# A change to a kernel

A Trainium2 kernel in raw Bass. Each change is traced through the code before it is run; then its result is given, and at the end why.

## The inputs

From the reference program:

~~~python
kernel_name = 'mk_cond_resid_d2_seqx_r2_710a6b'
~~~

The reference program's inputs, by name, type and shape:

~~~text
x: float32 [8, 512, 512]
cond_1024: float32 [8, 512]
mask_Bx1x1xS_ff0: float32 [8, 1, 1, 512]
L0_cond_c_attn_w: float32 [512, 1536]
L0_cond_c_attn_b: float32 [1536]
L0_cond_c_proj_w: float32 [512, 512]
L0_cond_c_proj_b: float32 [512]
L0_cond_uk_w: float32 [512, 512]
L0_cond_uk_b: float32 [512]
L0_cond_uv_w: float32 [512, 512]
L0_cond_uv_b: float32 [512]
L1_cond_Wx: float32 [512, 512]
L1_cond_Wh: float32 [512, 512]
L1_cond_b: float32 [512]
~~~

## The kernel

This version passes the check below. Parts that the changes do not touch are left out, as marked.

~~~python
from contextlib import ExitStack
import concourse.bass as bass
from concourse import mybir
P = 128
Q = 32
B = 8
S = 512
D = 512
H = 16
DH = D // H
C = D // P
HC = H // C
BLOCKS = S // P
PAIRS = B // 2
TRIPS = BLOCKS * PAIRS
UNITS = 2 * H
HEADS = TRIPS * UNITS
GROUPS = HEADS // HC
STEPS = S // (BLOCKS * PAIRS)
HALF = STEPS // 2
OUTS = S // HALF
SCALE = DH ** -0.5
ROOT = DH ** 0.5
BANK = 512
GROUP = 4
FIRST = (BLOCKS - 1) * P
PROBS = 4
TURNED = 6
TILES = 2
VTILES = 3
TURN_LAG = 4
PV_LAG = 10
F32 = mybir.dt.float32
F32R = mybir.dt.float32r
ALU = mybir.AluOpType
ACT = mybir.ActivationFunctionType
AX = mybir.AxisListType
WEIGHT_LOADS = 16 * 2
SETUP_LOADS = 16 * 11
LAGS = {
    "DVE": {"xsplit": 0.7, "q": 0.7, "k": 0.7, "v": 0.2, "imgscore": 0.2, "score": 0.2, "turn": 0.2, "imgprob": 0.0,
            "total": 0.5, "norm": 0.2, "attnlow": 0.9, "proj": 0.2, "step": 0.1, "hist": 0.8},
    "ACT": {"xsplit": 0.0, "q": 0.2, "k": 0.2, "score": 0.8, "turn": 0.2, "imgprob": 0.2, "imgturn": 0.2,
            "rowturn": 0.2, "norm": 0.6, "step": 0.5, "out": 0.2},
    "POOL": {"mskload": 0.9, "mskscale": 1.0, "vstore": 1.0, "out": 1.0, "q": 1.3, "k": 1.3},
    "SP": {"xload": 0.8, "vimgload": 0.9, "kqload": 1.4, "vload": 0.5},
}
DENSE_KINDS = ("q", "k", "v", "imgscore", "imgturn", "rowturn", "proj", "out")
def block_of(g):
    return g // PAIRS
def main_order():
    out, seen, loads = [], set(), [("kqload", group, 0, 0.0) for group in range(TILES)]
    loads += [("vload", group, 0, 0.0) for group in range(VTILES)]
    def emit(events):
        for event in events:
            out.append(event)
            seen.add(event[:3])
            for load in list(loads):
                trip, k = divmod(load[1], 8)
                if (("k", trip, k % C) if load[0] == "kqload" else ("vstore", trip, k // C)) in seen:
                    out.append(load)
                    loads.remove(load)
    def chunk(g, c):
        return [("q", g, c, 1.5), ("k", g, c, 1.5), ("imgscore", g, c, 0.5)]
    def values(g, e):
        return [("v", g, e, 2.7), ("vstore", g, e, 0.0)]
    def begin(g):
        return [("xsplit", g, k, 0.0) for k in range(2)]
    def finish(g):
        return ([("proj", g, c, 1.5) for c in range(C)] + [("xload", g + 2, 0, 0.0)] * (g + 2 < TRIPS)
                + [("finished", g, 0, 0.0)])
    emit([("xload", 0, 0, 0.0), ("xload", 1, 0, 0.0), ("mskload", 0, 0, 0.0), ("mskload", 0, 1, 0.0), ("mskscale", 0, 0, 0.0), ("mskscale", 0, 1, 0.0),
          ("vimgload", 0, 0, 0.0)] + begin(0) + chunk(0, 0) + chunk(0, 1) + chunk(0, 2))
    side, until = [], 0
    for u in range(HEADS + 2 * H):
        g, h = divmod(u, UNITS)
        block, h2 = divmod(u, H)
        if h == 0 and g < TRIPS:
            side, until = values(g, 0) + chunk(g, 3) + values(g, 1), 9
        if h == 10:
            side, until = [], UNITS - 1
            if 0 < g <= TRIPS:
                side += finish(g - 1)
            if g + 1 < TRIPS:
                at = max(len(side) - 1, 0)
                side[at:at] = begin(g + 1)
                side += chunk(g + 1, 0) + chunk(g + 1, 1) + chunk(g + 1, 2)
        if h2 == 8 and 0 < block <= 2 * TRIPS:
            emit([("norm", block - 1, 0, 0.9)])
            if block < 2 * TRIPS:
                emit([("vimgload", block // 2, block % 2, 0.0)])
        if h2 == 9 and 0 < block <= 2 * TRIPS:
            emit([("attnlow", block - 1, 0, 0.0)])
            if block + 1 < 2 * TRIPS:
                emit([("mskscale", (block + 1) // 2, (block + 1) % 2, 0.0)])
        if u >= PV_LAG and (u - PV_LAG) % HC == 0 and u - PV_LAG < HEADS:
            v = (u - PV_LAG) // HC
            if v + VTILES < GROUPS:
                loads.append(("vload", v + VTILES, 0, 0.0))
            emit([("pv", v, 0, 0.1 + 0.213 * (block_of(v // 8) + 1))])
        if TURN_LAG <= u < HEADS + TURN_LAG:
            v = u - TURN_LAG
            emit([("turn", v, 0, 0.05 + 0.11 * (block_of(v // UNITS) + 1))])
        if u < HEADS:
            if u % HC == HC - 1 and u // HC + TILES < GROUPS:
                loads.append(("kqload", u // HC + TILES, 0, 0.0))
            emit([("score", u, 0, max(0.11, 0.053 * (block_of(g) + 1)) + 0.1)])
            if h2 == 15 and block + 2 < 2 * TRIPS:
                emit([("mskload", (block + 2) // 2, block % 2, 0.0)])
        if 0 < block <= 2 * TRIPS:
            emit({1: [("imgprob", block - 1, 0, 0.0)], 2: [("total", block - 1, 0, 0.0)],
                  4: [("imgturn", block - 1, 0, 0.15)], 5: [("rowturn", block - 1, 0, 0.5)]}.get(h2, []))
        take = len(side) if g >= TRIPS or h >= until else -(-len(side) // (until + 1 - h))
        emit(side[:take])
        side = side[take:]
    return out
def order():
    main = main_order()
    begins = {g: n for n, (kind, g, i, _) in enumerate(main) if (kind, i) == ("proj", 0)}
    ends = {g: n for n, (kind, g, i, _) in enumerate(main) if kind == "finished"}
    place = {}
    for b in range(BLOCKS - 1):
        first, last = ends[(b + 1) * PAIRS - 1] + 1, begins[(b + 2) * PAIRS - 1]
        whole = sum(w for *_, w in main[first:last])
        done, n = 0.0, 0
        for at in range(first, last):
            done += main[at][3]
            while n < P and (done >= whole * (n + 0.5) / P
                             or at + 1 == begins.get((b + 1) * PAIRS + n // STEPS)):
                place.setdefault(at, []).append(b * P + n)
                n += 1
        assert n == P
    plan = {name: [] for name in ("PE", "DVE", "ACT", "POOL", "SP")}
    clock = 0.0
    def put(kind, g, i, w):
        nonlocal clock
        plan["PE"].append((len(plan["PE"]), kind, g, i))
        clock += w
        for name, lags in LAGS.items():
            if kind in lags or (name, kind, g) == ("ACT", "xsteps", 0):
                plan[name].append((clock + lags.get(kind, 0.0), kind, g, i))
    def step(t):
        if t % GROUP == 0 and t < FIRST:
            put("xsteps", t // GROUP, 0, 0.9)
        put("step", t, 0, 1.05)
        if t % GROUP == GROUP - 1:
            put("hist", t // GROUP, 0, 0.0)
        if t >= FIRST and t // GROUP + 1 < S // GROUP:
            put("xpart", t // GROUP + 1, t % GROUP, 0.2)
        if t % HALF == 2 and t > HALF:
            put("out", t // HALF - 1, 0, 0.5)
    for at, (kind, g, i, w) in enumerate(main):
        put(kind, g, i, w)
        for t in place.get(at, []):
            step(t)
    for c in range(C):
        put("xpart", FIRST // GROUP, c, 0.2)
    for t in range(FIRST, S):
        step(t)
        clock += 0.7
    put("out", OUTS - 1, 0, 0.5)
    return {name: [event[1:] for event in sorted(plan[name], key=lambda event: event[0])] for name in plan}
def attention_recurrence(nc, x, cond, mask, w_qkv, b_qk, b_v, w_proj, b_proj, uk_w, uk_b, uv_w, uv_b,
                         w_x, w_h, b_h, ident_in, causal_in, headmask_in, out):
    ORDER = order()
    JOB, DONE, uses, turn = {}, {}, [0, 0, 0], 0
    for kind, g, i in ORDER["PE"]:
        if kind in DENSE_KINDS:
            n = turn % (2 if ("xsteps", 0, 0) in JOB else 3)
            JOB[kind, g, i] = n, uses[n]
            uses[n] += 1
            turn += 1
            DONE[kind, g, i] = turn
        elif (kind, g) == ("xsteps", 0):
            JOB[kind, g, i] = 2, uses[2]
    with ExitStack() as ctx:
        def sb(name, shape, dt=F32):
            return ctx.enter_context(nc.sbuf_tensor(name, shape, dt))
        def sem(name):
            return ctx.enter_context(nc.semaphore(name))
        wqkv_hi = sb("wqkv_hi", [P, C, 3 * D], F32R)
        wqkv_lo = sb("wqkv_lo", [P, C, 3 * D], F32R)
        wproj_hi = sb("wproj_hi", [P, C, D], F32R)
        wproj_lo = sb("wproj_lo", [P, C, D], F32R)
        wx = sb("wx", [P, C, D])
# ... lines 186 to 188 left out
        bproj = sb("bproj", [P, C])
        bx = sb("bx", [P, C])
        ukb = sb("ukb", [P, C])
        ident = sb("ident", [P, P])
        causal = sb("causal", [P, P])
        xin = sb("xin", [P, 2, C, 2 * P])
        xT_hi = sb("xT_hi", [P, C, 2 * P], F32R)
        xT_lo = sb("xT_lo", [P, C, 2 * P], F32R)
        qs_hi = sb("qs_hi", [P, 2, 2 * P], F32R)
        qs_lo = sb("qs_lo", [P, 2, 2 * P], F32R)
        ks_hi = sb("ks_hi", [P, 2, 2 * P], F32R)
        ks_lo = sb("ks_lo", [P, 2, 2 * P], F32R)
        kq_tiles = sb("kq", [P, TILES, HC * (P + S)], F32R)
        vbuf = sb("vbuf", [P, 2 * D + VTILES * BLOCKS * P])
        msk = sb("msk", [P, 2, S])
        kimg = sb("kimg", [P, C, B, HC])
        kimgx = sb("kimgx", [P, C, B, 2 * HC], F32R)
        vimg = sb("vimg", [H, D])
        probs = sb("probs", [P, PROBS, S])
        probsT = sb("probsT", [P, TURNED, S])
        nmax = sb("nmax", [P, 2, H])
        nimg = sb("nimg", [P, 2, 2, H])
        rowsum = sb("rowsum", [P, 2, H])
        dimg = sb("dimg", [P, 2, H])
        pimg = sb("pimg", [P, 2, H])
# ... lines 214 to 216 left out
        attnT_hi = sb("attnT_hi", [P, C, 2 * P], F32R)
        attnT_lo = sb("attnT_lo", [P, C, 2 * P], F32R)
        x1T = sb("x1T", [P, C, 2 * P])
        spread = sb("spread", [P, 2, D])
        x1 = sb("x1", [P, C, 2 * P * PAIRS])
        pre = sb("pre", [P, C, Q])
        states = sb("states", [P, 4 * (P + 1) + 4])
# ... lines 224 to 226 left out
        dense = [ctx.enter_context(nc.psum_tensor(f"dense{i}", [P, BANK], F32)) for i in range(2)]
        scores = [ctx.enter_context(nc.psum_tensor(f"scores{i}", [P, BANK], F32)) for i in range(2)]
        turned = [ctx.enter_context(nc.psum_tensor(f"turned{i}", [P, BANK], F32)) for i in range(2)]
        pv = ctx.enter_context(nc.psum_tensor("pv", [P, BANK], F32))
        rec = ctx.enter_context(nc.psum_tensor("rec", [P, BANK], F32))
# ... lines 232 to 256 left out
        kq_dram = nc.dram_tensor("kq_dram", [3, PAIRS, P, C, 2, P + S], F32, kind="Internal").ap()
        v_dram = nc.dram_tensor("v_dram", [B, S, D], F32, kind="Internal").ap()
        vimg_dram = nc.dram_tensor("vimg_dram", [B, H, D], F32, kind="Internal").ap()
# ... lines 260 to 270 left out
        image_ready = sem("image_ready")
        kimg_ready = sem("kimg_ready")
        x_loaded = [[sem(f"x_loaded{i}_{k}") for k in range(2)] for i in range(2)]
        msk_loaded = [sem(f"msk_loaded{e}") for e in range(2)]
        vimg_loaded = sem("vimg_loaded")
        vimg_stored = sem("vimg_stored")
        mask_scaled = sem("mask_scaled")
        mask_ready = sem("mask_ready")
        q_high = sem("q_high")
        k_high = sem("k_high")
        q_stored = [sem(f"q_stored{i}") for i in range(2)]
        k_stored = [sem(f"k_stored{i}") for i in range(2)]
        tile_loaded = [sem(f"tile_loaded{i}") for i in range(TILES)]
        v_stored = [sem(f"v_stored{e}") for e in range(2)]
        v_loaded = [sem(f"v_loaded{i}") for i in range(VTILES)]
        dense_ready = sem("dense_ready")
        dense_copied = [sem(f"dense_copied{i}") for i in range(3)]
        scores_ready = sem("scores_ready")
        shifted_ready = sem("shifted_ready")
        probs_ready = sem("probs_ready")
        turned_ready = sem("turned_ready")
        turned_copied = [sem(f"turned_copied{i}") for i in range(2)]
        pv_done = sem("pv_done")
        dimg_ready = sem("dimg_ready")
        pimg_ready = sem("pimg_ready")
# ... lines 296 to 299 left out
        attn_ready = sem("attn_ready")
        attn_high = sem("attn_high")
        attn_split = sem("attn_split")
# ... lines 303 to 313 left out
        def folded(ap):
            return ap.rearrange("p (j f c) -> p f j c", j=C, f=C)
        def bank(kind, g, i):
            return banks[JOB[kind, g, i][0]]
        def copied(kind, g, i):
            return dense_copied[JOB[kind, g, i][0]]
        def wait_bank(eng, kind, g, i):
            n, before = JOB[kind, g, i]
            if before:
                eng.wait_ge(dense_copied[n], before)
        def wait_dense(eng, kind, g, i):
            eng.wait_ge(dense_ready, DONE[kind, g, i])
        def wait_copied(eng, kind, g, i):
            n, before = JOB[kind, g, i]
            eng.wait_ge(dense_copied[n], before + 1)
        def heads_tile(group):
            n = P + P * (block_of(group // 8) + 1)
            return kq_tiles[:, group % TILES, 0:HC * n].rearrange("p (j n) -> p j n", j=HC)
        def rec_bank(k):
            return scores[0] if k >= FIRST // GROUP and k % 2 == 0 else rec
        def state_tile(t):
            s = t % GROUP
            at = P * s if s < GROUP - 1 else P * s + GROUP
            return states[:, at:at + P].rearrange("p (f q) -> p f q", f=C)
        def state_cells(t):
            return state_tile(t).rearrange("p f (b z) -> p f b z", z=GROUP)[:, :, :, (t + 1) % GROUP]
        def x1_cells(g, f, e):
            p, r = divmod(g, PAIRS)
            if p % 2 == 0:
                return x1[:, f, :].rearrange("p (m b s) -> p b m s", b=B, s=GROUP)[:, 2 * r + e]
            return x1[:, f, :].rearrange("p (b s m) -> p b m s", b=B, s=GROUP)[:, 2 * r + e]
        def x1_group(k):
            b, m = divmod(k, P // GROUP)
            if b % 2 == 0:
                return x1[:, :, B * GROUP * m:B * GROUP * (m + 1)]
            return x1[:].rearrange("p f (n m) -> p f n m", m=P // GROUP)[:, :, :, m]
        def split_product(out, hi, lo, moving_hi, moving_lo, first, last):
            pe = nc.tensor
            pe.matmul(out, hi, moving_hi, start=first, stop=False)
            pe.matmul(out, hi, moving_lo, start=False, stop=False)
            return pe.matmul(out, lo, moving_hi, start=False, stop=last)
        def halves(e):
            return [(slice(None), slice(C // 2 * k, C // 2 * (k + 1)), slice(P * e, P * e + P)) for k in range(2)]
        block = ctx.enter_context(nc.Block())
        @block.sync
        def _(sp):
            for tile, a in ((ident[:], ident_in), (cond_sb, cond), (ukb[:], uk_b), (headmask, headmask_in),
                            (bv[:], uv_b.rearrange("(a n) -> a n", a=1).broadcast_to([P, D])),
                            (bqk[:], b_qk), (bproj[:], b_proj), (bx[:], b_h), (causal[:], causal_in),
                            (uk_raw, uk_w), (uv_raw, uv_w)):
                sp.dma_start(tile, a).then_inc(setup_loaded, 16)
            for i in range(2 * C):
                f, half = divmod(i, 2)
                sp.dma_start(raw_qkv[i], w_qkv[:, f, W2 * half:W2 * (half + 1)]).then_inc(qkv_loaded[i], 16)
            sp.wait_ge(setup_turned, 2 * C)
            for c in range(C):
                sp.dma_start(raw_proj[c], w_proj[:, c, :]).then_inc(proj_loaded, 16)
            for kind, g, i in ORDER["SP"]:
                p, r = divmod(g, PAIRS)
                if kind == "xload":
                    if g > 1:
                        wait_copied(sp, "proj", g - 2, C - 2)
                        wait_copied(sp, "proj", g - 2, C - 1)
                    for k in range(2):
                        sp.dma_start(xin[:, g % 2, 2 * k:2 * k + 2, :], x[g, :, 2 * k:2 * k + 2, :]
                                     ).then_inc(x_loaded[g % 2][k], 16)
                elif kind == "vimgload":
                    if (g, i) == (0, 0):
                        sp.wait_ge(vimg_stored, 16)
                    else:
                        sp.wait_ge(attn_summed, 2 * g + i)
                    sp.dma_start(vimg[:], vimg_dram[2 * r + i, :, :]).then_inc(vimg_loaded, 16)
                elif kind == "kqload":
                    trip, k = divmod(g, 8)
                    p, r = divmod(trip, PAIRS)
                    e, c = divmod(k, C)
                    sp.wait_ge(q_stored[c % 2], 48 * (2 * trip + c // 2 + 1))
                    sp.wait_ge(k_stored[c % 2], 48 * (2 * trip + c // 2 + 1))
                    if g >= TILES:
                        sp.wait_ge(scores_ready, HC * (g - TILES + 1))
                    for part in range(3):
                        sp.dma_start(heads_tile(g)[Q * part:Q * part + Q].bitcast(F32),
                                     kq_dram[part, r, :, c, e, 0:P + P * (p + 1)]
                                     .rearrange("(j d) t -> d j t", d=Q)).then_inc(tile_loaded[g % TILES], 16)
                elif kind == "vload":
                    trip, k = divmod(g, 8)
                    p, r = divmod(trip, PAIRS)
                    e, c = divmod(k, C)
                    sp.wait_ge(v_stored[e], 16 * (trip + 1))
                    if g >= VTILES:
                        sp.wait_ge(pv_done, g - VTILES + 1)
                    sp.dma_start(vtile[g % VTILES][:, 0:p + 1, :],
                                 v_dram[2 * r + e, 0:P * (p + 1), P * c:P * c + P]
                                 .rearrange("(n q) d -> q n d", q=P)).then_inc(v_loaded[g % VTILES], 16)
        @block.gpsimd
        def _(pool):
# ... lines 410 to 415 left out
            for kind, g, i in ORDER["POOL"]:
                p, r = divmod(g, PAIRS)
                if kind == "mskload":
                    if g == 0:
                        pool.wait_ge(low_ready, 2 * C)
                    else:
                        pool.wait_ge(shifted_ready, UNITS * (g - 1) + H * (i + 1))
                    pool.dma_start(msk[:, i, 0:P * (p + 1)], mask[2 * r + i, 0, 0:1, 0:P * (p + 1)]
                                   .broadcast_to([P, P * (p + 1)])).then_inc(msk_loaded[i], 16)
# ... lines 425 to 431 left out
                elif kind in ("q", "k"):
                    wait_copied(pool, kind, g, i)
                    if kind == "q":
                        parts, at, stored = (qs_hi, qs_hi, qs_lo), 0, q_stored
                    else:
                        parts, at, stored = (ks_hi, ks_lo, ks_hi), P * (p + 1), k_stored
                    for part, src in enumerate(parts):
                        pool.dma_start(kq_dram[part, r, :, i, :, at:at + P],
                                     src[:, i % 2, :].bitcast(F32).rearrange("p (e t) -> p e t", e=2)
                                     ).then_inc(stored[i % 2], 16)
                elif kind == "vstore":
                    wait_copied(pool, "v", g, i)
                    pool.dma_start(v_dram[2 * r + i, P * p:P * p + P, :], vnew[:, i, :]).then_inc(v_stored[i], 16)
# ... lines 445 to 448 left out
            for e in range(2):
                pool.wait_ge(v_stored[e], 16 * TRIPS)
            pool.wait_ge(vimg_stored, 16)
        @block.scalar
        def _(act):
# ... lines 454 to 461 left out
            def set_bias(k):
                if k == FIRST // GROUP:
                    act.wait_ge(shifted_ready, HEADS)
                act.copy(rec_bank(k)[:, 0:P], bxrows).then_inc(bias_set, 1)
            act.wait_ge(bx_turned, 1)
            for kind, g, i in ORDER["ACT"]:
                p, r = divmod(g, PAIRS)
                if kind == "xsplit":
                    act.wait_ge(x_loaded[g % 2][i], 16 * (g // 2 + 1))
                    if g:
                        wait_dense(act, "v", g - 1, 1)
                    act.copy(xT_hi[:, 2 * i:2 * i + 2, :], xin[:, g % 2, 2 * i:2 * i + 2, :]).then_inc(xT_high, 1)
                elif kind in ("q", "k"):
                    wait_dense(act, kind, g, i)
                    n = 2 * g + i // 2
                    if kind == "q":
                        hi, t, stored, high = qs_hi, 0, q_stored, q_high
                        if g or i > 1:
                            wait_dense(act, "imgscore", *((g, i - 2) if i > 1 else (g - 1, i + 2)))
                    else:
                        hi, t, stored, high = ks_hi, 1, k_stored, k_high
                    if n:
                        act.wait_ge(stored[i % 2], 48 * n)
                    act.activation(hi[:, i % 2, :], bank(kind, g, i)[:, 0:2 * P], ACT.Identity,
                                   bias=bqk[:, t, i:i + 1]).then_inc(high, 1)
                elif kind == "score":
                    trip, u = divmod(g, UNITS)
                    n = P * (block_of(trip) + 1)
                    e, h = divmod(u, H)
                    act.wait_ge(shifted_ready, g + 1)
                    act.activation(probs[:, g % PROBS, 0:n], probs[:, g % PROBS, 0:n], ACT.Exp, scale=-1.0,
                                   bias=nmax[:, e, h:h + 1], accum_out=rowsum[:, e, h:h + 1]).then_inc(probs_ready, 1)
                elif kind == "turn" and g % 2:
                    n = P * (block_of(g // UNITS) + 1)
                    act.wait_ge(turned_ready, g + 1)
# ... lines 497 to 503 left out
                elif kind == "imgturn":
                    wait_dense(act, kind, g, 0)
                    if g:
                        act.wait_ge(attn_summed, g)
                    act.copy(pimgT[:], bank(kind, g, 0)[0:H, 0:P]).then_inc(copied(kind, g, 0), 1)
                elif kind == "rowturn":
                    wait_dense(act, kind, g, 0)
                    act.copy(spread[:, 1, :], bank(kind, g, 0)[:, :]).then_inc(copied(kind, g, 0), 1)
                elif kind == "norm":
                    for k, mine in enumerate(halves(g % 2)):
                        act.wait_ge(attn_ready, 2 * g + k + 1)
                        act.copy(attnT_hi[mine], x1T[mine]).then_inc(attn_high, 1)
                elif kind == "xsteps":
                    act.wait_ge(bank_marked, 1)
# ... lines 518 to 536 left out
        def _(dve):
            def split_qkv(i):
                f, half = divmod(i, 2)
                part = slice(W2 * half, W2 * (half + 1))
                dve.wait_ge(high_ready, i + 1)
                dve.tensor_tensor(wqkv_lo[:, f, part], raw_qkv[i], wqkv_hi[:, f, part].bitcast(F32), ALU.subtract
                                  ).then_inc(low_ready, 1)
# ... lines 544 to 585 left out
            for kind, g, i in ORDER["DVE"]:
# ... lines 587 to 611 left out
                elif kind == "score":
                    trip, u = divmod(g, UNITS)
                    n = P * (block_of(trip) + 1)
                    e, h = divmod(u, H)
                    dve.wait_ge(scores_ready, g + 1)
                    if g >= PROBS:
                        dve.wait_ge(turned_ready, g - PROBS + 1)
                    if h == 0:
                        dve.wait_ge(mask_ready, 2 * trip + e + 1)
                    if h % HC == 0:
                        wait_copied(dve, "imgscore", trip, h // HC)
                    dve.tensor_tensor_reduce(out=probs[:, g % PROBS, 0:n], in0=scores[g % 2][:, 0:n],
                                             in1=msk[:, e, 0:n], scale=-SCALE, scalar=nimg[:, trip % 2, e, h:h + 1],
                                             op0=ALU.add, op1=ALU.min, accum_out=nmax[:, e, h:h + 1]
                                             ).then_inc(shifted_ready, 1)
                elif kind == "turn" and g % 2 == 0:
                    n = P * (block_of(g // UNITS) + 1)
                    dve.wait_ge(turned_ready, g + 1)
                    if g >= TURNED:
# ... lines 631 to 647 left out
                elif kind == "norm":
                    dve.wait_ge(attn_summed, g + 1)
                    wait_copied(dve, "rowturn", g, 0)
                    for mine in halves(g % 2):
                        chunks = mine[1]
                        dve.tensor_tensor(x1T[mine], pv[:, :].rearrange("p (c q) -> p c q", c=C)[:, chunks, :],
                                          rbc[:, chunks, :], ALU.mult).then_inc(attn_ready, 1)
                elif kind == "attnlow":
                    for k, mine in enumerate(halves(g % 2)):
                        dve.wait_ge(attn_high, 2 * g + k + 1)
                        dve.tensor_tensor(attnT_lo[mine], x1T[mine], attnT_hi[mine].bitcast(F32),
                                          ALU.subtract).then_inc(attn_split, 1)
                elif kind == "proj":
                    wait_dense(dve, kind, g, i)
                    if i == 0 and g >= PAIRS:
                        dve.wait_ge(hist_kept, STEPS // GROUP * (g - PAIRS + 1))
                    for e in range(2):
                        mine = slice(P * e, P * e + P)
                        last = dve.scalar_tensor_tensor(
                            out=x1_cells(g, i, e), in0=bank(kind, g, i)[:, mine].rearrange("p (m s) -> p m s", s=GROUP),
                            scalar=bproj[:, i:i + 1], in1=xin[:, g % 2, i, mine].rearrange("p (m s) -> p m s", s=GROUP),
                            op0=ALU.add, op1=ALU.add)
                    last.then_inc(copied(kind, g, i), 1)
# ... lines 671 to 673 left out
                elif kind == "hist":
                    dve.wait_ge(h_ready, GROUP * (g + 1) + 1)
                    o, at = divmod(GROUP * g, HALF)
                    if at == 0 and o > 1:
                        wait_dense(dve, "out", o - 2, 0)
                    dve.tensor_tensor(hist[:, o % 2, :, :, at:at + GROUP], diagonal,
                                      x1_group(g).rearrange("p f (b s) -> p f b s", s=GROUP), ALU.add
                                      ).then_inc(hist_kept, 1)
        @block.tensor
        def _(pe):
            pe.wait_ge(setup_loaded, SETUP_LOADS)
            for e, (raw, banks) in enumerate(((uk_raw, scores + turned), (uv_raw, dense + [pv, scores[1]]))):
                for f in range(C):
                    if (e, f) == (1, C - 1):
# ... lines 688 to 699 left out
                                     start=f == 0, stop=f == C - 1)
            last.then_inc(setup_product, 1)
            pe.wait_ge(setup_copied, 2 * C + 2)
            for f in range(C):
                last = pe.matmul(turned[0][:, :], rbc[:, f, :], image_w[1][:, f, :],
                                 start=f == 0, stop=f == C - 1)
            last.then_inc(setup_product, 1)
            pe.wait_ge(image_ready, 2)
            pe.wait_ge(kimg_ready, HC + 3)
            pe.wait_ge(h_ready, 1)
            pe.wait_ge(zeroed, 2)
            for kind, g, i in ORDER["PE"]:
                if kind in DENSE_KINDS:
                    wait_bank(pe, kind, g, i)
                    d = bank(kind, g, i)
                if kind in ("q", "k"):
                    if (kind, g, i) == ("q", 0, 0):
                        pe.wait_ge(low_ready, 2 * C)
                    w0 = D * (kind == "k") + P * i
                    for f in range(C):
                        if kind == "q" and i == 0 and f % 2 == 0:
                            pe.wait_ge(xT_low, 2 * g + f // 2 + 1)
                        last = split_product(d[:, 0:2 * P], wqkv_hi[:, f, w0:w0 + P], wqkv_lo[:, f, w0:w0 + P],
                                             xT_hi[:, f, :], xT_lo[:, f, :], f == 0, f == C - 1)
                    last.then_inc(dense_ready, 1)
                elif kind == "v":
                    mine = slice(P * i, P * i + P)
                    for f in range(C):
                        last = split_product(d[:, :], xT_hi[:, f, mine], xT_lo[:, f, mine],
                                             wqkv_hi[:, f, 2 * D:3 * D], wqkv_lo[:, f, 2 * D:3 * D],
                                             f == 0, f == C - 1)
                    last.then_inc(dense_ready, 1)
                elif kind == "imgscore":
                    wait_copied(pe, "q", g, i)
                    r = g % PAIRS
                    for e in range(2):
                        at, mine = 2 * HC * e, slice(P * e, P * e + P)
                        pe.matmul(d[:, at:at + 2 * HC], qs_hi[:, i % 2, mine], kimgx[:, i, 2 * r + e, :],
                                  start=True, stop=False)
                        last = pe.matmul(d[:, at:at + HC], qs_lo[:, i % 2, mine], kimgx[:, i, 2 * r + e, 0:HC],
                                         start=False, stop=True)
                    last.then_inc(dense_ready, 1)
                elif kind == "score":
                    trip, u = divmod(g, UNITS)
                    n = P * (block_of(trip) + 1)
                    group, j = divmod(g, HC)
                    if j == 0:
                        pe.wait_ge(tile_loaded[group % TILES], 48 * (group // TILES + 1))
                    if g > 1:
                        pe.wait_ge(shifted_ready, g - 1)
                    pe.matmul(scores[g % 2][:, 0:n], heads_tile(group)[0:3 * Q, j, 0:P],
                              heads_tile(group)[0:3 * Q, j, P:P + n], start=True, stop=True).then_inc(scores_ready, 1)
                elif kind == "turn":
                    p = block_of(g // UNITS)
                    pe.wait_ge(probs_ready, g + 1)
                    if g > 1:
                        pe.wait_ge(turned_copied[g % 2], g // 2)
                    for k in range(p + 1):
                        last = pe.transpose(turned[g % 2][:, P * k:P * k + P], probs[:, g % PROBS, P * k:P * k + P], ident[:])
                    last.then_inc(turned_ready, 1)
                elif kind == "pv":
                    p = block_of(g // 8)
                    c = g % C
                    for parity in range(2):
                        pe.wait_ge(turned_copied[parity], 2 * g + 2)
                    pe.wait_ge(v_loaded[g % VTILES], 16 * (g // VTILES + 1))
                    if c == 0 and g:
                        pe.wait_ge(attn_ready, 2 * (g // C))
                    for k in range(p + 1):
                        for j in range(HC):
                            last = pe.matmul(pv[Q * j:Q * j + Q, P * c:P * c + P],
                                             vtile[g % VTILES][:, k, Q * j:Q * j + Q],
                                             probsT[:, (HC * g + j) % TURNED, P * k:P * k + P],
                                             start=c == 0 and k == 0, stop=False, skip_group_check=True)
                    last.then_inc(pv_done, 1)
                elif kind == "imgturn":
                    pe.wait_ge(pimg_ready, g + 1)
                    pe.transpose(d[0:H, 0:P], pimg[:, g % 2, :], ident[:]).then_inc(dense_ready, 1)
                elif kind == "rowturn":
                    pe.wait_ge(rinv_ready, g + 1)
                    for c in range(C):
                        last = pe.transpose(d[:, P * c:P * c + P],
                                            rinvx[:, HC * c:HC * c + HC, :].rearrange("p j q -> p (j q)"), ident[:])
                    last.then_inc(dense_ready, 1)
                elif kind == "norm":
                    wait_copied(pe, "imgturn", g, 0)
                    pe.wait_ge(vimg_loaded, 16 * (g + 1))
                    for c in range(C):
                        last = pe.matmul(pv[:, P * c:P * c + P], vimg[:, P * c:P * c + P], pimgT[:],
                                         start=False, stop=True, skip_group_check=True)
                    last.then_inc(attn_summed, 1)
                elif kind == "proj":
                    if g == 0 and i == 0:
                        pe.wait_ge(low_ready, 3 * C)
                    if i == 0:
                        pe.wait_ge(attn_split, 4 * g + 4)
                    for c in range(C):
                        last = split_product(d[:, 0:2 * P], wproj_hi[:, c, P * i:P * i + P],
                                             wproj_lo[:, c, P * i:P * i + P], attnT_hi[:, c, :],
                                             attnT_lo[:, c, :], c == 0, c == C - 1)
                    last.then_inc(dense_ready, 1)
                elif kind in ("xsteps", "xpart"):
                    if g == 0:
                        pe.wait_ge(weights_loaded, WEIGHT_LOADS)
                        wait_bank(pe, "xsteps", 0, 0)
                        pe.transpose(rec[:, 0:P], ident[:], ident[:]).then_inc(bank_marked, 1)
                    if g % (P // GROUP) == 0 and i == 0:
                        trip = g // (P // GROUP) * PAIRS + PAIRS - 1
                        for c in (C - 2, C - 1):
                            wait_copied(pe, "proj", trip, c)
                    pe.wait_ge(bias_set, g + 1)
                    for f in range(C) if kind == "xsteps" else (i,):
                        for j in range(C):
                            pe.matmul(rec_bank(g)[Q * j:Q * j + Q, 0:P], x1_group(g)[:, f],
# ... lines 814 to 823 left out
                elif kind == "out":
                    pe.wait_ge(hist_kept, (g + 1) * HALF // GROUP)
                    for f in range(C):
                        last = pe.transpose(d[:, P * f:P * f + P],
                                            hist[:, g % 2, f, :, :].rearrange("p b s -> p (b s)"), ident[:])
                    last.then_inc(dense_ready, 1)
def kernel(x, cond_1024, mask_Bx1x1xS_ff0, L0_cond_c_attn_w, L0_cond_c_attn_b, L0_cond_c_proj_w,
           L0_cond_c_proj_b, L0_cond_uk_w, L0_cond_uk_b, L0_cond_uv_w, L0_cond_uv_b, L1_cond_Wx,
# ... lines 832 to 842 left out
    def folded(a, axis):
        axis %= a.ndim
        cut = a.reshape(a.shape[:axis] + (C, C, Q) + a.shape[axis + 1:])
        return np.swapaxes(cut, axis, axis + 1).reshape(a.shape)
    def chunked(a):
        return np.swapaxes(a.reshape((C, P) + a.shape[1:]), 0, 1)
# ... lines 849 to 864 left out
    aps = {name: nc.dram_tensor(name, a.shape, mybir.dt.from_np(a.dtype), kind="ExternalInput").ap()
           for name, a in arrays.items()}
    out = nc.dram_tensor("out", (B, S, D), F32, kind="ExternalOutput").ap()
# ... lines 868 to 870 left out
~~~

## The check

Each version is built for the chip and then run in the instruction-level simulator with its race detector on. The run must end, and the outputs must be finite and agree with the reference within bounds. A version can fail by a data race, a semaphore race, a deadlock, NaN or inf, wrong values, a read of memory that it has not written, or a refusal by the build. The simulator fills memory that was never written with NaN and refuses most reads of bytes that still belong to an earlier tile. The race detector takes semaphore waits and drains, with what follows from them, as order. Queue order serves between TensorE's matmuls and transposes, except in the row-tile case below; on another engine it does not order a compute instruction's write after an earlier compute instruction's read, whatever the distance. It also counts as data races, when nothing orders them, two engines on one PSUM bank and 32-partition quadrant, reads included; two matmuls from different row tiles of one tiling mode into one bank and quadrant; and two Pool instructions in which different Q7 cores both read or both write the same 16 partitions, the cores being counted from each operand's start partition. A wait on an engine's compute instruction covers its earlier compute instructions. Most reads of SBUF or PSUM bytes last written under another tensor's name are refused, padding included.

## Change 1, to the kernel above

~~~diff
--- before.py
+++ after.py
@@ -26,7 +26,7 @@
 FIRST = (BLOCKS - 1) * P
 PROBS = 4
 TURNED = 6
-TILES = 2
+ROOM = 2 * HC * (P + S)
 VTILES = 3
 TURN_LAG = 4
 PV_LAG = 10
@@ -45,11 +45,26 @@
     "POOL": {"mskload": 0.9, "mskscale": 1.0, "vstore": 1.0, "out": 1.0, "q": 1.3, "k": 1.3},
     "SP": {"xload": 0.8, "vimgload": 0.9, "kqload": 1.4, "vload": 0.5},
 }
-DENSE_KINDS = ("q", "k", "v", "imgscore", "imgturn", "rowturn", "proj", "out")
+DENSE_KINDS = ("vfirst", "q", "k", "v", "imgscore", "imgturn", "rowturn", "proj", "out")
 def block_of(g):
     return g // PAIRS
+def tile_places():
+    places, counts = [], [0] * (ROOM // (HC * 2 * P))
+    for group in range(GROUPS):
+        first = group // (8 * PAIRS) * 8 * PAIRS
+        size = HC * P * (block_of(group // 8) + 2)
+        n = (group - first) % (ROOM // size)
+        over = [m + 1 for m, (_, _, _, at, width) in enumerate(places)
+                if at < n * size + size and n * size < at + width]
+        counts[n] += 1
+        places.append((max(over, default=0), n, counts[n], n * size, size))
+    for n in range(len(counts)):
+        mine = [m for m, place in enumerate(places) if place[1] == n]
+        assert all(places[b][0] > a for a, b in zip(mine, mine[1:]))
+    return places
+PLACES = tile_places()
 def main_order():
-    out, seen, loads = [], set(), [("kqload", group, 0, 0.0) for group in range(TILES)]
+    out, seen, loads = [], set(), [("kqload", group, 0, 0.0) for group in range(GROUPS) if not PLACES[group][0]]
     loads += [("vload", group, 0, 0.0) for group in range(VTILES)]
     def emit(events):
         for event in events:
@@ -63,7 +78,7 @@
     def chunk(g, c):
         return [("q", g, c, 1.5), ("k", g, c, 1.5), ("imgscore", g, c, 0.5)]
     def values(g, e):
-        return [("v", g, e, 2.7), ("vstore", g, e, 0.0)]
+        return [("vfirst", g, e, 1.45), ("v", g, e, 1.45), ("vstore", g, e, 0.0)]
     def begin(g):
         return [("xsplit", g, k, 0.0) for k in range(2)]
     def finish(g):
@@ -78,7 +93,7 @@
         if h == 0 and g < TRIPS:
             side, until = values(g, 0) + chunk(g, 3) + values(g, 1), 9
         if h == 10:
-            side, until = [], UNITS - 1
+            side, until = [], UNITS - 1 if g + 1 < TRIPS else H
             if 0 < g <= TRIPS:
                 side += finish(g - 1)
             if g + 1 < TRIPS:
@@ -102,17 +117,18 @@
             v = u - TURN_LAG
             emit([("turn", v, 0, 0.05 + 0.11 * (block_of(v // UNITS) + 1))])
         if u < HEADS:
-            if u % HC == HC - 1 and u // HC + TILES < GROUPS:
-                loads.append(("kqload", u // HC + TILES, 0, 0.0))
+            if u % HC == HC - 1:
+                loads += [("kqload", group, 0, 0.0) for group in range(GROUPS) if PLACES[group][0] == u // HC + 1]
             emit([("score", u, 0, max(0.11, 0.053 * (block_of(g) + 1)) + 0.1)])
             if h2 == 15 and block + 2 < 2 * TRIPS:
                 emit([("mskload", (block + 2) // 2, block % 2, 0.0)])
         if 0 < block <= 2 * TRIPS:
             emit({1: [("imgprob", block - 1, 0, 0.0)], 2: [("total", block - 1, 0, 0.0)],
                   4: [("imgturn", block - 1, 0, 0.15)], 5: [("rowturn", block - 1, 0, 0.5)]}.get(h2, []))
-        take = len(side) if g >= TRIPS or h >= until else -(-len(side) // (until + 1 - h))
-        emit(side[:take])
-        side = side[take:]
+        share = sum(w for *_, w in side) / max(until + 1 - h, 1)
+        while side and (g >= TRIPS or h >= until or side[0][3] == 0.0 or share > side[0][3] / 2):
+            share -= side[0][3]
+            emit([side.pop(0)])
     return out
 def order():
     main = main_order()
@@ -120,16 +136,17 @@
     ends = {g: n for n, (kind, g, i, _) in enumerate(main) if kind == "finished"}
     place = {}
     for b in range(BLOCKS - 1):
-        first, last = ends[(b + 1) * PAIRS - 1] + 1, begins[(b + 2) * PAIRS - 1]
-        whole = sum(w for *_, w in main[first:last])
-        done, n = 0.0, 0
-        for at in range(first, last):
-            done += main[at][3]
-            while n < P and (done >= whole * (n + 0.5) / P
-                             or at + 1 == begins.get((b + 1) * PAIRS + n // STEPS)):
-                place.setdefault(at, []).append(b * P + n)
-                n += 1
-        assert n == P
+        first = ends[(b + 1) * PAIRS - 1] + 1
+        for n in range(PAIRS):
+            last = begins[(b + 1) * PAIRS + n]
+            whole = sum(w for *_, w in main[first:last])
+            done, t = 0.0, 0
+            for at in range(first, last):
+                done += main[at][3]
+                while t < STEPS and (done >= whole * (t + 0.5) / STEPS or at + 1 == last):
+                    place.setdefault(at, []).append(b * P + n * STEPS + t)
+                    t += 1
+            first = last
     plan = {name: [] for name in ("PE", "DVE", "ACT", "POOL", "SP")}
     clock = 0.0
     def put(kind, g, i, w):
@@ -165,12 +182,13 @@
     ORDER = order()
     JOB, DONE, uses, turn = {}, {}, [0, 0, 0], 0
     for kind, g, i in ORDER["PE"]:
-        if kind in DENSE_KINDS:
+        if kind in DENSE_KINDS and kind != "v":
             n = turn % (2 if ("xsteps", 0, 0) in JOB else 3)
-            JOB[kind, g, i] = n, uses[n]
+            JOB["v" if kind == "vfirst" else kind, g, i] = n, uses[n]
             uses[n] += 1
             turn += 1
-            DONE[kind, g, i] = turn
+        if kind in DENSE_KINDS and kind != "vfirst":
+            DONE[kind, g, i] = len(DONE) + 1
         elif (kind, g) == ("xsteps", 0):
             JOB[kind, g, i] = 2, uses[2]
     with ExitStack() as ctx:
@@ -198,7 +216,7 @@
         qs_lo = sb("qs_lo", [P, 2, 2 * P], F32R)
         ks_hi = sb("ks_hi", [P, 2, 2 * P], F32R)
         ks_lo = sb("ks_lo", [P, 2, 2 * P], F32R)
-        kq_tiles = sb("kq", [P, TILES, HC * (P + S)], F32R)
+        kq_tiles = sb("kq", [P, ROOM], F32R)
         vbuf = sb("vbuf", [P, 2 * D + VTILES * BLOCKS * P])
         msk = sb("msk", [P, 2, S])
         kimg = sb("kimg", [P, C, B, HC])
@@ -280,7 +298,7 @@
         k_high = sem("k_high")
         q_stored = [sem(f"q_stored{i}") for i in range(2)]
         k_stored = [sem(f"k_stored{i}") for i in range(2)]
-        tile_loaded = [sem(f"tile_loaded{i}") for i in range(TILES)]
+        tile_loaded = [sem(f"tile_loaded{i}") for i in range(1 + max(place[1] for place in PLACES))]
         v_stored = [sem(f"v_stored{e}") for e in range(2)]
         v_loaded = [sem(f"v_loaded{i}") for i in range(VTILES)]
         dense_ready = sem("dense_ready")
@@ -327,8 +345,8 @@
             n, before = JOB[kind, g, i]
             eng.wait_ge(dense_copied[n], before + 1)
         def heads_tile(group):
-            n = P + P * (block_of(group // 8) + 1)
-            return kq_tiles[:, group % TILES, 0:HC * n].rearrange("p (j n) -> p j n", j=HC)
+            _, _, _, at, size = PLACES[group]
+            return kq_tiles[:, at:at + size].rearrange("p (j n) -> p j n", j=HC)
         def rec_bank(k):
             return scores[0] if k >= FIRST // GROUP and k % 2 == 0 else rec
         def state_tile(t):
@@ -389,12 +407,13 @@
                     e, c = divmod(k, C)
                     sp.wait_ge(q_stored[c % 2], 48 * (2 * trip + c // 2 + 1))
                     sp.wait_ge(k_stored[c % 2], 48 * (2 * trip + c // 2 + 1))
-                    if g >= TILES:
-                        sp.wait_ge(scores_ready, HC * (g - TILES + 1))
+                    after, n, *_ = PLACES[g]
+                    if after:
+                        sp.wait_ge(scores_ready, HC * after)
                     for part in range(3):
                         sp.dma_start(heads_tile(g)[Q * part:Q * part + Q].bitcast(F32),
                                      kq_dram[part, r, :, c, e, 0:P + P * (p + 1)]
-                                     .rearrange("(j d) t -> d j t", d=Q)).then_inc(tile_loaded[g % TILES], 16)
+                                     .rearrange("(j d) t -> d j t", d=Q)).then_inc(tile_loaded[n], 16)
                 elif kind == "vload":
                     trip, k = divmod(g, 8)
                     p, r = divmod(trip, PAIRS)
@@ -709,8 +728,11 @@
             pe.wait_ge(h_ready, 1)
             pe.wait_ge(zeroed, 2)
             for kind, g, i in ORDER["PE"]:
-                if kind in DENSE_KINDS:
-                    wait_bank(pe, kind, g, i)
+                if kind == "vfirst":
+                    wait_bank(pe, "v", g, i)
+                elif kind in DENSE_KINDS:
+                    if kind != "v":
+                        wait_bank(pe, kind, g, i)
                     d = bank(kind, g, i)
                 if kind in ("q", "k"):
                     if (kind, g, i) == ("q", 0, 0):
@@ -722,13 +744,14 @@
                         last = split_product(d[:, 0:2 * P], wqkv_hi[:, f, w0:w0 + P], wqkv_lo[:, f, w0:w0 + P],
                                              xT_hi[:, f, :], xT_lo[:, f, :], f == 0, f == C - 1)
                     last.then_inc(dense_ready, 1)
-                elif kind == "v":
+                elif kind in ("vfirst", "v"):
                     mine = slice(P * i, P * i + P)
-                    for f in range(C):
-                        last = split_product(d[:, :], xT_hi[:, f, mine], xT_lo[:, f, mine],
+                    for f in range(C // 2) if kind == "vfirst" else range(C // 2, C):
+                        last = split_product(bank("v", g, i)[:, :], xT_hi[:, f, mine], xT_lo[:, f, mine],
                                              wqkv_hi[:, f, 2 * D:3 * D], wqkv_lo[:, f, 2 * D:3 * D],
                                              f == 0, f == C - 1)
-                    last.then_inc(dense_ready, 1)
+                    if kind == "v":
+                        last.then_inc(dense_ready, 1)
                 elif kind == "imgscore":
                     wait_copied(pe, "q", g, i)
                     r = g % PAIRS
@@ -744,7 +767,8 @@
                     n = P * (block_of(trip) + 1)
                     group, j = divmod(g, HC)
                     if j == 0:
-                        pe.wait_ge(tile_loaded[group % TILES], 48 * (group // TILES + 1))
+                        _, at, loads, *_ = PLACES[group]
+                        pe.wait_ge(tile_loaded[at], 48 * loads)
                     if g > 1:
                         pe.wait_ge(shifted_ready, g - 1)
                     pe.matmul(scores[g % 2][:, 0:n], heads_tile(group)[0:3 * Q, j, 0:P],
~~~

### Trace

1. The diff, hunk by hunk.
 - `TILES` becomes `ROOM = 2 * HC * (P + S)`.
 - `tile_places` gives each head group (wait count, slot, load number, offset, size) in `kq_tiles`.
 - `main_order` queues `kqload` by these places.
 - Kind `"v"` splits into `"vfirst"` and `"v"`, in a dense PSUM bank.
 - Side work is spread by weight, and `until` is `H` for the last trip.
 - `order` places recurrence steps 32 per trip instead of 128 per block.
 - `JOB` is recorded at `vfirst`, `DONE` at `v`.
 - `kq_tiles` is `[P, ROOM]`, and `tile_loaded` has one semaphore per slot.
 - SP and PE waits use `PLACES`, and the PE code for v is halved.

2. Sizes. HC=4, TRIPS=16, UNITS=32, HEADS=512, GROUPS=128, with 32 groups per block. `ROOM` = 2\*4\*640 = 5120, equal to the old `TILES * HC * (P + S)`. `size` is 1024, 1536, 2048, 2560 for blocks 0 to 3, giving 5, 3, 2, 2 slots. `counts` has 5120//1024 = 5 entries. The greatest end is 2560\*2 = 5120, in bounds. `heads_tile` slices exactly `size` elements, and j times n = 4\*(P+P(p+1)) matches.

3. Does a load overwrite live bytes? Block 0: groups 0..4 have after 0, group 5 after 1, group 31 (slot 1) after 27. Block 1: group 32 covers 0..1536, over slots 0 and 1 (groups 30 and 31), so after 32. Group 33 covers 1536..3072 and meets group 31, so after 32. Group 34 covers 3072..4608 and meets groups 28 and 29, so after 30. Block 2: group 64 meets 63, after 64; group 65 (2048..4096) meets 63 at 1536..3072, after 64. Block 3: groups 96 and 97 both meet 95 (2048..4096), after 96. `over` scans every earlier place, so a leftover tail counts too. `sp.wait_ge(scores_ready, HC * after)` then covers all score reads, and each read followed its own load's wait, so write after write is ordered as well.

4. Semaphores per slot. Slot 2 has loads 2,7,12,17,22,27 (numbers 1..6), then group 34 as number 7. PE waits `48 * loads`, i.e. 336, after three DMAs of 16 each. The Trainium skill (DMA page) warns that two DMAs in flight on one semaphore can fill each other's count. Three parts share one here, but the wait takes their full total, and the next load in the slot waits beyond the previous group's scores: 34 after 30 > 27; 32 after 32 > 30; 33 after 32 > 31; 35 after 33 > 32; 66 after 65 > 64; 98 after 97 > 96. The assertion demands this and holds. Group 34 may be issued before 32 and 33, but on another semaphore.

5. Can group 32 deadlock, its wait being for all of block 0? Its load is appended at u=127 and emitted right after `score` 127, key c+1.4 on SP. Score 128 needs it. An SP item that sorts ahead although it needs PE work past score 128 would have to be emitted by c+0.9 (`vload`), c+0.6 (`xload`) or c+0.5 (`vimgload`). At u=128 come turn 0.16, score about 0.21, then `vfirst` 1.45; the next `vload` follows `vstore` at u=129 or pv at u=130, later than c+1.8. None sorts ahead. The same holds at u=256 and u=384, where weights are larger. This costs a stall, with no cycle.

6. Is each load emitted before its score? In trip 0, group 3 is gated on `("k",0,3)`. Side weight is 9.3 over 10 heads: h=0 share 0.93 > 0.725 emits `vfirst`; h=1 share 0.872 emits `v` and `vstore`; h=2 share 0.8 > 0.75 emits q; h=3 share 0.7 emits none; h=4 share 0.817 emits k; h=5 imgscore. Group 3 is needed at h=12. The second `vfirst` comes at h=6 or 7 (2.9/4 ties with 0.725) and `v` by h=9, where `h >= until` flushes. Groups of the next trip need k(g+1,0..2), all flushed by h=31, with k(g+1,0) around h=23 while score needs it at the next h=0.

7. Can another dense job take the bank between `vfirst` and `v`? With two banks, two dense jobs between would wait on v's own copy and hang PE. First pair: h=0 to 1. Second: h=6/7 to 8/9. `imgturn` and `rowturn` are at h2=4 and 5, outside both. `norm` at h2=8 writes `pv`, not a dense bank. Only `out` remains: outs are 16 steps apart and a trip holds 32 steps, so three heads contain at most one. It takes the other bank, whose earlier copy does not need v.

8. Does the switch from three banks to two fall inside a pair? `xsteps` 0 waits `uses[2]` copies. The first step is placed soon after `finished` of trip 3, which is emitted at g=4, h past 10, when v of trip 4 is complete. No pair is open.

9. Counts. `DONE[...] = len(DONE) + 1` is set at `v`, matching the only `then_inc(dense_ready, 1)` of the pair; an `out` between gets the smaller number and increments first. `JOB` is keyed `"v"`, as `bank("v", g, i)` and `copied` look it up. `wait_bank` runs at `vfirst` only. The `elif` for `xsteps` still fires, since that kind is not dense.

10. Accumulation. `vfirst` runs f=0,1 with start at f=0; `v` runs f=2,3 with stop at 3. The Trainium skill (PSUM page) says `first_mm` clears bits only in its own bank and quadrants. Work between uses `scores`, `turned`, `pv`, `rec` or the other dense bank. `rec` as dense bank 2 occurs only before `xsteps` 0, which step 8 places outside a pair. The partial sum survives. `xT_hi` is rewritten only after `wait_dense(act, "v", g - 1, 1)`, which covers the earlier half.

11. Steps and `proj`. `proj` g waits `STEPS // GROUP * (g - PAIRS + 1)` hists: 8 for g=4, 32 for g=7. New placement puts steps 0..31 before `begins[4]` and steps 96..127 before `begins[7]`, since `at + 1 == last` flushes them. On DVE the last hist has key c+0.8 and `proj` c+1.5+0.2, so hist precedes. The start of a block's steps stays after `ends[(b+1)*PAIRS-1]`, and PE waits the `proj` copies.

12. Side work with `until = H` at g=15: finish(14) has weight 6, share 6/7 = 0.857 at h=10, after `attnlow` 29 at h2=9. On DVE, `attnlow` key is c+0.9 and `proj` at least c+1.7. For middle trips `xload` g+1 still precedes `begin(g+1)`, both after the fourth `proj`. ACT's `xsplit` at lag 0 passes only exps emitted within 0.8, while `proj` alone weighs 1.5, so the turns before it have their exps ahead. The cycle closes.

13. Left-out lines: the DVE `v` copy and the `banks` list are unseen; neither is altered by the diff.

14. Weighing. The riskiest new access is the kq load over bytes of differently sized earlier tiles, closed by `sp.wait_ge(scores_ready, HC * after)`; next is the open v group with one bank left for others, closed by the h positions. No fault was found, so the forecast is a pass, with residual risk in queue order among unseen lines.

Verdict before the run: it passes the check (chance of passing: 85 in 100).

### Result

The version passed the check. It also gave the right result on a Trainium2 chip.

## Why change 1 passed

A near version failed with a data race:

~~~text
RaceCondition: Single-core race (core 0)
READ(attnT_hi) without proper synchronization with prior op WRITE(attnT_hi) which is Activation instruction #1540, but this READ is only synchronized with Activation instructions through #1537.
Prior Instruction I-5781 : ACT TensorCopy wait:S[attn_ready]>=61 out=[dt.float32r@attnT_hi_set:[[1024, 128], [256, 2], [1, 128]]] in=[dt.float32@x1T_set:[[1024, 128], [256, 2], [1, 128]]]  update:S[attn_high]++1
[cut]
~~~

From that version to this one:

~~~diff
--- before.py
+++ after.py
@@ -94,5 +94,5 @@
             side, until = values(g, 0) + chunk(g, 3) + values(g, 1), 9
         if h == 10:
-            side, until = [], UNITS - 1
+            side, until = [], UNITS - 1 if g + 1 < TRIPS else H
             if 0 < g <= TRIPS:
                 side += finish(g - 1)
~~~

The tightest place is `attnT_hi`. `proj` of trip 14 reads both halves, and `norm` 30 (trip 15, e=0) rewrites one.

`proj` waits for `attn_split` ≥ 4\*14+4 = 60, which does not make ACT's rewrite follow those reads. PE order does: the ACT copy waits on `attn_ready`, DVE's product on `attn_summed` ≥ 31, and PE increments that in `norm` 30. The four `proj` must therefore stand before `norm` 30, emitted at g=15, h=24.

`until` = `H` does that: weight 6 over 7 heads is 0.857 > 0.75 at h=10, and everything left is flushed at h=16. Middle trips carry 16.5 of weight and emit their `proj` at h=11, 13, 15 and 17.

In the near version `until` stays 31 and only `finish(14)` is queued, so 6/(32-h) passes 0.75 first at h=25, after `norm` 30. The message's writer waits for `attn_ready` ≥ 61 = 2\*30+0+1, the first half copy of `norm` 30. The unnamed reader is likely a `proj` matmul of trip 14. That PE order serves here follows from the code and the stated rules of the check.

The trace in hindsight. The forecast was right. Step 12 did the deciding arithmetic, 6/7 = 0.857 at h=10, but compared it only with `attnlow` 29, behind it. It did not test `norm` 30 at h=24, which the near version's run shows to be the hazard, and step 14 ranked other accesses as riskiest.

Step 6 is false in "k(g+1,0) around h=23": 9/11 = 0.818 emits it at h=21, which is harmless.

The tile places, slot counts and 48\*7 = 336 recount correctly. Step 7's "at most one" `out` rests on step spacing, not on a placement count. Step 13 names the unseen DVE copy and `banks` list. The result settles, for the simulator, the doubts about queue order and about the open v bank.

To carry over. When a change spreads queued work by weight, recompute for the last trip, where the queue is shorter, at which head each reader is emitted. Compare that with the next writer of the same buffer if only issue order on PE keeps the two apart.
